# A change to a kernel

A Trainium2 kernel in raw Bass. Each change is traced through the code before it is run; then its result is given, and at the end why.

## The inputs

From the reference program:

~~~python
kernel_name = 'mk_macaron_d1_jaxref_r8_90f061'
~~~

The reference program's inputs, by name, type and shape:

~~~text
L0_attn_x: float32 [8, 1024, 128]
L0_attn_W_in: float32 [128, 772]
L0_attn_conv_w: float32 [512, 4]
L0_attn_conv_b: float32 [512]
L0_attn_dt_bias: float32 [4]
L0_attn_A_log: float32 [4]
L0_attn_D: float32 [4]
L0_attn_norm_w: float32 [256]
L0_attn_W_out: float32 [256, 128]
L0_ffn_router_w: float32 [8, 128]
L0_ffn_w_gate: float32 [8, 128, 256]
L0_ffn_w_up: float32 [8, 128, 256]
L0_ffn_w_down: float32 [8, 256, 128]
~~~

## The kernel

This version passes the check below. Parts that the changes do not touch are left out, as marked.

~~~python
import concourse.bass as bass
from concourse import mybir
from contextlib import ExitStack
P = 128
D = 128
BATCH, SEQ = 8, 1024
N = BATCH * SEQ
TILES = N // P
E = 8
H = 256
XB = 4
T = 512
HALF = TILES // 2
SLOTS = N // T + E - 1
REGION = N // 2 + T
WROW = 2 * H + 2 * D
LN_EPS = 1e-5
INNER = 2 * D
HEADS, HD = 4, 64
STATE = 128
CONV = INNER + 2 * STATE
CH = CONV // P
CONV_K = 4
ZW = INNER + HEADS
CT = SEQ // P
FLOOR = -110.0
# ... lines 27 to 29 left out
i32 = mybir.dt.int32
ALU = mybir.AluOpType
ACT = mybir.ActivationFunctionType
AX = mybir.AxisListType
ds = bass.ds
class Chain:
    def __init__(self, eng, sem, base=0):
        self.eng, self.sem, self.base, self.n = eng, sem, base, 0
    def __call__(self, ins):
        ins.then_inc(self.sem, 1)
        self.n += 1
        self.eng.wait_ge(self.sem, self.base + self.n)
def bc(ap, shape):
    return ap.broadcast_to(shape)
def build(nc, io, out):
    ctx = ExitStack()
    with ctx:
        def sb(name, shape, dt=fp32):
            return ctx.enter_context(nc.sbuf_tensor(name, shape, dt))
        def sem(name):
            return ctx.enter_context(nc.semaphore(name))
        banks = [ctx.enter_context(nc.psum_tensor(f"bank{i}", [P, 512], fp32)) for i in range(8)]
# ... lines 52 to 57 left out
        after = sb("after", [P, P])
        ones = sb("ones", [P, P])
# ... lines 60 to 64 left out
        zeros = sb("zeros", [P, T // P * D])
        slot_no = sb("slot_no", [P, SLOTS])
        rw_sb = sb("rw_sb", [D, E])
# ... lines 68 to 74 left out
        w_dram = nc.dram_tensor("w_split", (E * P, 2 * WROW), fp32, kind="Internal").ap()
        xd_dram = [nc.dram_tensor(f"x_dispatched{h}", (E * REGION, D), fp32, kind="Internal").ap() for h in range(2)]
        yd_dram = [nc.dram_tensor(f"y_dispatched{h}", (SLOTS * T, D), fp32, kind="Internal").ap() for h in range(2)]
        class MixerWeights:
            STEPS = CONV_K + 2
            def __init__(self, tb):
                self.w_in = tb("w_in", [D, ZW + CONV])
                self.cw = tb("conv_w_rows", [D, CONV_K, CONV])
                self.scaled = tb("w_scaled", [D, CONV])
                self.norm_w = tb("norm_w", [P, 2])
                self.s_in = sem("mixer_weights_in")
                self.s_a = sem("mixer_a_exp")
                self.s_al = sem("mixer_a_clamped")
                self.s_chain = sem("mixer_weights_chain")
            def load(self, sp):
                for to, of in ((self.w_in[:], io["W_in"]), (self.cw[:], io["conv_wT"].partition_broadcast(P)),
                               (conv_b[:], io["conv_bT"]), (w_out[:], io["W_out"].rearrange("(c p) d -> p c d", p=P)),
                               (self.norm_w[:], io["norm_wT"]), (dt_bias[:], io["dt_bias"].partition_broadcast(P)),
                               (neg_a[:], io["A_log"].partition_broadcast(P)), (d_skip[:], io["D"].partition_broadcast(P))):
                    sp.dma_start(to, of).then_inc(self.s_in, 16)
            def start(self, dve):
                self.c = Chain(dve, self.s_chain)
                dve.wait_ge(self.s_in, 16 * 8)
            def split(self, high, low, of):
                self.c(nc.vector.tensor_copy(high, of))
                self.c(nc.vector.tensor_tensor(low, of, high.bitcast(fp32), ALU.subtract))
            def dve(self, dve, step):
                c = self.c
                if step < CONV_K:
                    c(nc.vector.tensor_tensor(self.scaled[:], self.w_in[:, INNER:INNER + CONV], self.cw[:, step, :], ALU.mult))
                    self.split(wc[0][:, step, :], wc[1][:, step, :], self.scaled[:])
                elif step == CONV_K:
                    for to, of in ((slice(0, INNER), slice(0, INNER)), (slice(INNER, ZW), slice(INNER + CONV, ZW + CONV))):
                        self.split(wz[0][:, to], wz[1][:, to], self.w_in[:, of])
                else:
                    for k in range(2):
                        c(nc.vector.tensor_scalar(w_out[:, k, :], w_out[:, k, :], self.norm_w[:, k:k + 1], None, ALU.mult))
                    nc.vector.tensor_scalar(neg_a[:], neg_a[:], 88.0, None, ALU.min).then_inc(self.s_al, 1)
            def act_end(self, act):
                act.wait_ge(self.s_al, 1)
                nc.scalar.activation(neg_a[:], neg_a[:], ACT.Exp).then_inc(self.s_a, 1)
            def dve_end(self, dve):
                dve.wait_ge(self.s_a, 1)
                self.c(nc.vector.tensor_scalar(neg_a[:], neg_a[:], -1.0, None, ALU.mult))
        class Setup:
            def __init__(self, tb):
                self.w_raw = tb("w_raw", [P, 2, WROW])
                self.w_two = [tb(f"w_two{i}", [P, 2 * WROW], f32r) for i in range(2)]
                self.s_x = [sem(f"x_loaded{b}") for b in range(BATCH // 2)]
                self.s_rw = sem("router_loaded")
                self.s_const = sem("constants_made")
                self.s_raw = [sem("raw_loaded0"), sem("raw_loaded1")]
                self.s_high = sem("weights_high")
                self.s_split = sem("weights_split")
                self.s_wst = [sem("weights_stored0"), sem("weights_stored1")]
            def sp(self, sp):
                for b in range(BATCH):
                    sp.dma_start(x_sb[:, CT * b:CT * b + CT, :],
                                 io["x"][b * SEQ:(b + 1) * SEQ, :].rearrange("(t p) d -> p t d", p=P)).then_inc(self.s_x[b // 2], 16)
                    if b == 0:
                        sp.dma_start(rw_sb[:], io["router_wT"]).then_inc(self.s_rw, 16)
                mixer_weights.load(sp)
                for e in range(E):
# ... lines 138 to 144 left out
            def act(self, act, q):
                act.wait_ge(self.s_split, q + 1)
                act.dma_start(w_dram[q * P:(q + 1) * P, :], self.w_two[q % 2][:].bitcast(fp32)).then_inc(self.s_wst[q % 2], 16)
            def act_end(self, act):
                for i in range(2):
                    act.wait_ge(self.s_wst[i], 16 * E // 2)
            def dve(self, dve, e):
                dve.wait_ge(self.s_raw[e % 2], 48 * (e // 2 + 1))
                if e >= 2:
                    dve.wait_ge(self.s_wst[e % 2], 16 * (e // 2))
                w = self.w_two[e % 2]
                nc.vector.tensor_copy(w[:, 0:WROW], self.w_raw[:, e % 2, :]).then_inc(self.s_high, 1)
                dve.wait_ge(self.s_high, e + 1)
                nc.vector.tensor_tensor(w[:, WROW:], self.w_raw[:, e % 2, :], w[:, 0:WROW].bitcast(fp32),
                                        ALU.subtract).then_inc(self.s_split, 1)
            def pool(self, pool):
                c = Chain(pool, sem("constants_chain"))
                nc.gpsimd.memset(ones[:], 1.0)
                nc.gpsimd.memset(ones_bf[:], 1.0)
                nc.gpsimd.memset(ident[:], 0.0)
                nc.gpsimd.memset(earlier8[:], 1.0)
                nc.gpsimd.memset(zeros[:], 0.0)
                c(nc.gpsimd.memset(region_step[:], float(REGION)))
                up = dict(pattern=[[1, P]], base=0, channel_multiplier=-1, fill=0.0)
                down = dict(pattern=[[-1, P]], base=0, channel_multiplier=1)
                nc.gpsimd.affine_select(out=ident[:], in_=ident[:], compare_op=ALU.not_equal, fill=1.0, **down)
                nc.gpsimd.affine_select(out=before_bf[:], in_=ones_bf[:], compare_op=ALU.is_gt, **up)
                nc.gpsimd.affine_select(out=upto[:], in_=ones[:], compare_op=ALU.is_ge, **up)
                nc.gpsimd.affine_select(out=after[:], in_=ones[:], compare_op=ALU.is_gt, fill=0.0, **down)
                nc.gpsimd.affine_select(out=earlier8[:], in_=earlier8[:], compare_op=ALU.is_gt,
                                        pattern=[[1, E], [-1, E]], base=0, channel_multiplier=0, fill=0.0)
                nc.gpsimd.memset(region_step[:, 0:1], 0.0)
                for to, pattern, base in ((rank8, [[-1, E]], E), (thresh, [[T, N // 2 // T]], 0), (slot_no, [[1, SLOTS]], 0),
                                          (region, [[REGION, E]], 0)):
                    last = nc.gpsimd.iota(to[:], pattern=pattern, base=base, channel_multiplier=0,
                                          allow_small_or_imprecise_dtypes=True)
                c(last)
                pool.sem_inc(self.s_const, 1)
        gate = sb("gate", [P, 2, TILES])
        slot_at = sb("slot_at", [P, 2, 2, SLOTS], i32)
        row = [sb("row1", [P, TILES], i32), sb("row2", [P, TILES], i32)]
        row_y = [sb("row_y1", [P, TILES], i32), sb("row_y2", [P, TILES], i32)]
        def rsqrt(c, r, v, tmp):
            c(nc.vector.tensor_scalar(r.bitcast(i32), v.bitcast(i32), -0.5, float(0x5F3759DF), ALU.mult, ALU.add))
            for _ in range(3):
                c(nc.vector.tensor_tensor(tmp, r, r, ALU.mult))
                c(nc.vector.scalar_tensor_tensor(out=tmp, in0=tmp, scalar=-0.5, in1=v, op0=ALU.mult, op1=ALU.mult))
                c(nc.vector.scalar_tensor_tensor(out=r, in0=tmp, scalar=1.5, in1=r, op0=ALU.add, op1=ALU.mult))
        def scatter(t, sent):
            for k in range(2):
                nc.gpsimd.indirect_dma_start(out=xd_dram[t // HALF], in_=xn_sb[:, t, :], in_offset=None,
                                             out_offset=bass.IndirectOffsetOnAxis(ap=row[k][:, t:t + 1], axis=0)
                                             ).then_inc(sent, 16)
        def gather(t, to, back):
            for k in range(2):
                nc.gpsimd.indirect_dma_start(out=to[k][:], out_offset=None, in_=yd_dram[t // HALF],
                                             in_offset=bass.IndirectOffsetOnAxis(ap=row_y[k][:, t:t + 1], axis=0)
                                             ).then_inc(back, 16)
        class Combine:
            s_back = [sem(f"rows_back{i}") for i in range(4)]
            s_one = sem("first_added")
            s_both = sem("both_added")
            def __init__(self, tb, layer):
                self.shift = TILES * layer
                self.y_in = [[tb(f"y_in{i}{k}", [P, D]) for k in range(2)] for i in range(4)]
            def wait_done(self, eng, tiles):
                eng.wait_ge(self.s_both, tiles + self.shift)
            def pool(self, pool, t):
                n = t + self.shift
                if n >= 4:
                    pool.wait_ge(self.s_both, n - 3)
                gather(t, self.y_in[n % 4], self.s_back[n % 4])
            def dve(self, dve, t):
                n = t + self.shift
                dve.wait_ge(self.s_back[n % 4], 32 * (n // 4 + 1))
                y = self.y_in[n % 4]
                nc.vector.scalar_tensor_tensor(out=x_sb[:, t, :], in0=y[0][:], scalar=gate[:, 0, t:t + 1],
                                               in1=x_sb[:, t, :], op0=ALU.mult, op1=ALU.add).then_inc(self.s_one, 1)
                dve.wait_ge(self.s_one, n + 1)
                nc.vector.scalar_tensor_tensor(out=x_sb[:, t, :], in0=y[1][:], scalar=gate[:, 1, t:t + 1],
                                               in1=x_sb[:, t, :], op0=ALU.mult, op1=ALU.add).then_inc(self.s_both, 1)
        def route(tag):
            with ExitStack() as tmp:
                tb = lambda name, shape, dt=fp32: tmp.enter_context(nc.sbuf_tensor(f"{tag}_{name}", shape, dt))
                route_in(tag, tb, Setup(tb) if tag == "r1" else None)
        def route_in(tag, tb, setup):
            G = 8
            Q = TILES // G
            QH = Q // 2
# ... lines 234 to 279 left out
            with nc.Block() as block:
                @block.vector
                def _(dve):
# ... lines 283 to 334 left out
                    def slots(h):
# ... lines 336 to 341 left out
                        c(nc.vector.tensor_tensor(cmp8t[:], bc(count[:].unsqueeze(2), ns), bc(thresh[:].unsqueeze(1), ns), ALU.is_gt))
                        c(nc.vector.tensor_reduce(need[:], cmp8t[:], AX.X, ALU.add))
                        c(nc.vector.tensor_reduce(total[:], need[:], AX.X, ALU.add))
                        c(nc.vector.tensor_tensor(cmp8[:], bc(need[:].unsqueeze(1), [P, E, E]), earlier8[:], ALU.mult))
                        c(nc.vector.tensor_reduce(first[:], cmp8[:], AX.X, ALU.add))
                        c(nc.vector.scalar_tensor_tensor(out=offset[:], in0=first[:], scalar=-float(T), in1=region[:],
                                                         op0=ALU.mult, op1=ALU.add))
# ... lines 349 to 389 left out
                def _(act):
                    def norm(q):
                        i = q % 2
                        act.wait_ge(s_ms, q + 1)
                        for j in range(G):
                            last = nc.scalar.activation(xn_sb[:, G * q + j, :], x_sb[:, G * q + j, :], ACT.Identity,
                                                        bias=shift[:, i, j:j + 1], scale=rstd[:, i, j:j + 1])
                        last.then_inc(s_xn, 1)
                    def xT_copy(q):
                        if q >= 2:
                            act.wait_ge(s_lg, q - 1)
                        for h in range(2):
                            act.wait_ge(s_tr, 2 * q + h + 1)
                            nc.scalar.activation(xT[q % 2][:, 512 * h:512 * h + 512], b_x[q % 2][h][:], ACT.Copy
                                                 ).then_inc(s_xT, 1)
                    if setup:
                        act.wait_ge(setup.s_x[0], 32)
                    norm(0)
                    norm(1)
                    xT_copy(0)
                    for q in range(Q):
                        if q + 1 < Q:
                            xT_copy(q + 1)
                        if q + 2 < Q:
                            if setup:
                                act.wait_ge(setup.s_x[(q + 2) // 2], 32)
                            norm(q + 2)
                        if setup and q >= 1:
                            setup.act(act, q - 1)
                    if setup:
                        setup.act(act, Q - 1)
                    act.wait_ge(s_selb, Q)
                    nc.scalar.activation(gate[:], best[:], ACT.Sigmoid).then_inc(s_gt, 1)
                    if setup:
                        setup.act_end(act)
                @block.tensor
                def _(pe):
                    def turn(q):
                        pe.wait_ge(s_xn, q + 1)
                        for h in range(2):
                            if q >= 2:
                                pe.wait_ge(s_xT, 2 * (q - 2) + h + 1)
                            for j in range(4):
                                last = pe.transpose(b_x[q % 2][h][:, j * P:(j + 1) * P], xn_sb[:, G * q + 4 * h + j, :], ident[:])
                            last.then_inc(s_tr, 1)
                    def logits(q):
                        pe.wait_ge(s_xT, 2 * q + 2)
                        if q >= 2:
                            pe.wait_ge(s_selb, q - 1)
                        for j in range(G):
                            last = pe.matmul(b_l[q % 2][:, j * E:(j + 1) * E], xT[q % 2][:, j * P:(j + 1) * P], rw_sb[:],
                                             start=True, stop=True)
                        last.then_inc(s_lg, 1)
                    def counts(q):
                        pe.wait_ge(s_selb, q + 1)
                        if q >= 2:
                            pe.wait_ge(s_row, q - 1)
                        if q == QH:
                            pe.wait_ge(s_tread, 1)
                        s = selb[q % 2]
                        out3 = b_p[q % 2][:, 0:G * E]
                        pe.matmul(out3, before_bf[:], s[:].rearrange("p t e -> p (t e)"), start=True, stop=False)
                        if q % QH:
                            pe.matmul(out3.rearrange("p (t e) -> p t e", e=E), ones_bf[:],
                                      bc(carry[q % 2][:].unsqueeze(1), [P, G, E]), start=False, stop=False)
                        for j in range(G - 1):
                            last = pe.matmul(b_p[q % 2][:, (j + 1) * E:G * E].rearrange("p (t e) -> p t e", e=E), ones_bf[:],
                                             bc(s[:, j:j + 1, :], [P, G - 1 - j, E]), start=False, stop=(j == G - 2))
                        last.then_inc(s_cnt, 1)
                    if setup:
                        pe.wait_ge(setup.s_const, 1)
                        pe.wait_ge(setup.s_rw, 16)
                    turn(0)
                    turn(1)
                    logits(0)
                    for q in range(Q):
                        if q + 1 < Q:
                            logits(q + 1)
                        counts(q)
                        if q % QH == QH - 1:
                            pe.wait_ge(s_row, q + 1)
                            pe.matmul(b_p[0][:, G * E:G * E + E], ones_bf[:], carry[(q + 1) % 2][:], start=True,
                                      stop=True).then_inc(s_total, 1)
                        if q + 2 < Q:
                            turn(q + 2)
                @block.gpsimd
                def _(pool):
                    if setup:
                        setup.pool(pool)
                    for t in range(HALF):
                        if t % G == 0:
                            pool.wait_ge(s_row, t // G + 1)
                        scatter(t, s_sent)
                    pool.wait_ge(s_sent, 16 * 2 * HALF)
                @block.sync
                def _(sp):
                    if setup:
                        setup.sp(sp)
                    for h in range(2):
                        sp.wait_ge(s_pad, h + 1)
                        for e in range(E):
                            at_e = sp.value_load(pad_at[0:1, h, e:e + 1], min_val=0, max_val=E * REGION - T)
                            sp.dma_start(xd_dram[h][ds(at_e, T), :].rearrange("(p j) d -> p (j d)", p=P),
                                         zeros[:]).then_inc(s_pw, 16)
                    sp.wait_ge(s_pw, 16 * 2 * E)
        def experts(tag, besides):
            with ExitStack() as tmp:
                experts_in(tag, besides, lambda name, shape, dt=fp32: tmp.enter_context(nc.sbuf_tensor(f"{tag}_{name}", shape, dt)))
        def experts_in(tag, besides, tb):
# ... lines 499 to 524 left out
            combine = Combine(tb, int(tag == "f2"))
            yd = [y.rearrange("(t p j) d -> t p j d", p=P, j=4) for y in yd_dram]
            TOTAL = 2 * SLOTS
            LAST = TOTAL - 1
            COMBINE = SLOTS + 4
            b_x, b_g, b_u, b_d, b_o = banks[0], banks[1:3], banks[3:5], banks[5], banks[6]
            with nc.Block() as block:
                @block.sync
                def _(sp):
                    def load(t, s):
                        h, n = divmod(t, SLOTS)
                        if t == SLOTS:
                            sp.wait_ge(s_sent, 16 * 2 * HALF)
                        at = sp.value_load(slot_at[0:1, h, 1, n:n + 1], min_val=0, max_val=E * REGION - T)
                        sp.dma_start(xr[s][:], xd_dram[h][ds(at, T), :].rearrange("(p j) d -> p j d", p=P)).then_inc(s_xr[s], 16)
                    def load_weights(t):
                        if t >= 3:
                            sp.wait_ge(s_dn, t - 2)
                        h, n = divmod(t, SLOTS)
                        at = sp.value_load(slot_at[0:1, h, 0, n:n + 1], min_val=0, max_val=(E - 1) * P)
                        sp.dma_start(w_slot[t % 3][:].bitcast(fp32), w_dram[ds(at, P), :]).then_inc(s_w[t % 3], 16)
                    def store(t, s):
                        sp.wait_ge(s_yr, t + 1)
                        sp.dma_start(yd[t // SLOTS][t % SLOTS], yr[s][:]).then_inc(s_yo[s], 16)
                    for t in range(XB):
                        load(t, t)
                        if t < 3:
                            load_weights(t)
                    for t in range(XB, TOTAL + XB + 2):
                        if t < TOTAL:
                            sp.wait_ge(s_tr, t - XB + 1)
                            load(t, t % XB)
                        if t - 1 < TOTAL:
                            load_weights(t - 1)
                        if t >= XB + 2:
                            store(t - XB - 2, t % 2)
                    for s in range(2):
                        sp.wait_ge(s_yo[s], 16 * ((TOTAL + 1 - s) // 2))
                @block.gpsimd
                def _(pool):
                    for t in range(HALF, TILES):
                        scatter(t, s_sent)
                    pool.wait_ge(s_sent, 16 * 2 * HALF)
                    for s in range(2):
                        pool.wait_ge(s_yo[s], 16 * ((SLOTS + 1 - s) // 2))
                    for t in range(HALF):
                        combine.pool(pool, t)
                @block.tensor
                def _(pe):
                    def turn(t):
                        s = t % XB
                        pe.wait_ge(s_xr[s], 16 * (t // XB + 1))
                        if not isinstance(t, int) or t >= 1:
                            pe.wait_ge(s_xl, t)
                        for j in range(4):
                            last = pe.transpose(b_x[:, j * P:(j + 1) * P], xr[s][:, j, :], ident[:])
                        last.then_inc(s_tr, 1)
                    def gate_up(t, s, half, later):
                        w = w_slot[t % 3]
                        pe.wait_ge(s_w[t % 3], 16 * (t // 3 + 1))
                        pe.wait_ge(s_xl, t + 1)
                        for c in range(2):
                            if later:
                                pe.wait_ge(s_hf, 2 * t - 1 + c)
                            for bank, at in ((b_g[c], c * P), (b_u[c], H + c * P)):
                                high, low = w[:, at:at + P], w[:, WROW + at:WROW + at + P]
                                pe.matmul(bank[:], high, xh[s][:], start=True, stop=False)
                                pe.matmul(bank[:], high, xl[s][:], start=False, stop=False)
                                last = pe.matmul(bank[:], low, xh[s][:], start=False, stop=True)
                            last.then_inc(s_gu, 1)
                    def down(t, s, later):
                        w = w_slot[t % 3]
                        if later:
                            pe.wait_ge(s_oT, t)
                        for c in range(2):
                            pe.wait_ge(s_hl, 2 * t + c + 1)
                            at = 2 * H + c * D
                            high, low = w[:, at:at + D], w[:, WROW + at:WROW + at + D]
                            pe.matmul(b_d[:], high, hh[s][c][:], start=(c == 0), stop=False)
                            pe.matmul(b_d[:], high, hl[s][c][:], start=False, stop=False)
                            last = pe.matmul(b_d[:], low, hh[s][c][:], start=False, stop=(c == 1))
                        last.then_inc(s_dn, 1)
                    def turn_out(t, later):
                        pe.wait_ge(s_oT, t + 1)
                        if later:
                            pe.wait_ge(s_yr, t)
                        for j in range(4):
                            last = pe.transpose(b_o[:, j * P:(j + 1) * P], oT[t % 2][:, j * P:(j + 1) * P], ident[:])
                        last.then_inc(s_ot, 1)
                    turn(0)
                    for t in range(TOTAL):
                        s = t % 2
                        if t < LAST:
                            turn(t + 1)
                        gate_up(t, s, t // 2, t >= 1)
                        if t >= 1:
                            down(t - 1, 1 - s, t >= 2)
                        if t >= 2:
                            turn_out(t - 2, t >= 3)
                    down(LAST, LAST % 2, True)
                    turn_out(LAST - 1, True)
                    turn_out(LAST, True)
                @block.scalar
                def _(act):
                    def x_high(t, s, later):
                        act.wait_ge(s_tr, t + 1)
                        if later:
                            act.wait_ge(s_gu, 2 * t - 2)
                        nc.scalar.activation(xh[s][:], b_x[:], ACT.Copy).then_inc(s_xh, 1)
                    def silu(t, later):
                        for c in range(2):
                            act.wait_ge(s_gu, 2 * t + c + 1)
                            if later:
                                act.wait_ge(s_hf, 2 * t - 1 + c)
                            nc.scalar.activation(sg[c][:], b_g[c][:], ACT.Silu).then_inc(s_sg, 1)
                    def down_copy(t):
                        act.wait_ge(s_dn, t + 1)
                        if t >= 2:
                            act.wait_ge(s_ot, t - 1)
                        nc.scalar.activation(oT[t % 2][:], b_d[:], ACT.Copy).then_inc(s_oT, 1)
                    def out_copy(t, s, later2):
                        act.wait_ge(s_ot, t + 1)
                        if later2:
                            act.wait_ge(s_yo[s], later2)
                        nc.scalar.activation(yr[s][:].rearrange("p j d -> p (j d)"), b_o[:], ACT.Copy).then_inc(s_yr, 1)
                    x_high(0, 0, False)
                    for t in range(TOTAL):
                        s = t % 2
                        if t < LAST:
                            x_high(t + 1, 1 - s, t + 1 >= 2)
                        silu(t, t >= 1)
                        if t >= 1:
                            down_copy(t - 1)
                        if t >= 2:
                            out_copy(t - 2, s, 16 * ((t - 2) // 2))
                    down_copy(LAST)
                    out_copy(LAST - 1, 1 - LAST % 2, 16 * ((LAST - 1) // 2))
                    out_copy(LAST, LAST % 2, 16 * (LAST // 2))
                    if besides:
                        besides.act_end(act)
                @block.vector
                def _(dve):
                    def x_low(t, s):
                        dve.wait_ge(s_xh, t + 1)
                        nc.vector.tensor_tensor(xl[s][:], b_x[:], xh[s][:].bitcast(fp32), ALU.subtract).then_inc(s_xl, 1)
                    def hidden(t, s, later):
                        for c in range(2):
                            dve.wait_ge(s_sg, 2 * t + c + 1)
                            if t >= 1:
                                dve.wait_ge(s_hl, 2 * t + c - 1)
                            nc.vector.tensor_tensor(hf[c][:], sg[c][:], b_u[c][:], ALU.mult).then_inc(s_hf, 1)
                        if later:
                            dve.wait_ge(s_dn, t - 1)
                        for c in range(2):
                            dve.wait_ge(s_hf, 2 * t + c + 1)
                            nc.vector.tensor_copy(hh[s][c][:], hf[c][:]).then_inc(s_hh, 1)
                        for c in range(2):
                            dve.wait_ge(s_hh, 2 * t + c + 1)
                            nc.vector.tensor_tensor(hl[s][c][:], hf[c][:], hh[s][c][:].bitcast(fp32),
                                                    ALU.subtract).then_inc(s_hl, 1)
                    x_low(0, 0)
                    if besides:
                        besides.start(dve)
                    for t in range(TOTAL):
                        s = t % 2
                        if t < LAST:
                            x_low(t + 1, 1 - s)
                        hidden(t, s, t >= 2)
                        if besides and 2 <= t < 2 + besides.STEPS:
                            besides.dve(dve, t - 2)
                        if 0 <= t - COMBINE < HALF // 2:
                            for n in range(2):
                                combine.dve(dve, 2 * (t - COMBINE) + n)
                    combine.wait_done(dve, HALF)
                    if besides:
                        besides.dve_end(dve)
        def mixer(tmp):
            def tb(name, shape, dt=fp32):
                return tmp.enter_context(nc.sbuf_tensor(name, shape, dt))
# ... lines 704 to 777 left out
            B = BATCH
            groups = [(k, h) for h in range(2) for k in range(CH)]
            CONVS = [[(1, 3)], [(1, 4)], [(1, 5)], [(1, 6)], [(1, 7)], [], [(2, 0), (2, 1)], [(2, 2)]]
            ZSTEPS = CT // 2
            AHEAD = 2 * CT + 4
            with nc.Block() as block:
                @block.gpsimd
                def _(pool):
                    nc.gpsimd.memset(xTb[0][:, 0:4].bitcast(fp32), 0.0).then_inc(s_zz, 1)
                    nc.gpsimd.memset(xTb[1][:, 0:4].bitcast(fp32), 0.0).then_inc(s_zz, 1)
                    def mask(t):
                        b, c = divmod(t, CT)
                        pool.wait_ge(s_da, b + 1)
                        if t >= 2:
                            pool.wait_ge(s_sg, t - 1)
                        nc.gpsimd.tensor_tensor(dam[t % 2][:], bc(da[b % 2][:, c, :].unsqueeze(2), [P, HEADS, P]),
                                                bc(upto[:].unsqueeze(1), [P, HEADS, P]), ALU.mult).then_inc(s_dm, 1)
                    def skip(t):
                        pool.wait_ge(s_tc, t + 1)
                        if t >= 2:
                            pool.wait_ge(s_y, t - 1)
                        nc.gpsimd.tensor_tensor(xsd[t % 2][:], tok[t % 2][:, 0:INNER].rearrange("p (h d) -> p h d", d=HD),
                                                bc(d_skip[:].unsqueeze(2), [P, HEADS, HD]), ALU.mult).then_inc(s_xd, 1)
                    mask(0)
                    skip(0)
                    for t in range(TILES):
                        if t + 1 < TILES:
                            mask(t + 1)
                            skip(t + 1)
                        if HALF <= t + AHEAD + 2 < TILES:
                            combine.pool(pool, t + AHEAD + 2)
                @block.tensor
                def _(pe):
                    def turn(b):
                        for h in range(2):
                            pe.wait_ge(s_xn, 2 * b + h + 1)
                            if b or h:
                                pe.wait_ge(s_ce, 8 * b)
                            for j in range(4):
                                last = pe.transpose(b_acc[h][:, j * P:(j + 1) * P], xn_sb[:, CT * b + 4 * h + j, :], ident[:])
                            last.then_inc(s_tr, 1)
                    def conv(b, g, first_tap=0, last_tap=CONV_K - 1):
                        n = 8 * b + g
                        k, h = groups[g]
                        if first_tap == 0:
                            pe.wait_ge(s_xl, 2 * b + 2)
                            if g >= 2:
                                pe.wait_ge(s_ce, n - 1)
# ... lines 826 to 833 left out
                    def zdt(b, c):
                        n = CT * b + c
                        pe.wait_ge(s_xl, 2 * b + 2)
                        z_bank_free(pe)
                        at = 4 + P * c
# ... lines 839 to 843 left out
                    def z_bank_free(pe):
                        if used[0]:
                            pe.wait_ge(s_zc, used[0])
                        if used[1]:
                            pe.wait_ge(s_q2, used[1])
                    def front(t):
                        b, c = divmod(t, CT)
# ... lines 851 to 860 left out
                        pe.matmul(b_tok[:, at + HEADS:at + 2 * HEADS], ones[:], da[b % 2][:, c, :], start=True,
                                  stop=True).then_inc(s_tk, 1)
                        if t >= 1:
                            pe.wait_ge(s_gm, t)
                        pe.matmul(b_g[:, 0:P], cs[2][:, cols], cs[3][:, cols], start=True, stop=True).then_inc(s_g, 1)
                        pe.wait_ge(s_dm, t + 1)
                        pe.matmul(b_seg[:], after[:], dam[t % 2][:].rearrange("p h i -> p (h i)"), start=True,
# ... lines 868 to 935 left out
                    def x_high(b):
                        for h in range(2):
                            act.wait_ge(s_tr, 2 * b + h + 1)
                            if b:
                                act.wait_ge(s_z, CT * b)
                                act.wait_ge(s_cv, 8 * b)
                            nc.scalar.activation(xTb[0][:, 4 + 512 * h:516 + 512 * h], b_acc[h][:], ACT.Copy).then_inc(s_xh, 1)
                    def norm(b, h):
                        act.wait_ge(s_lv, b + 1)
                        for t in range(CT * b + 4 * h, CT * b + 4 * h + 4):
                            last = nc.scalar.activation(xn_sb[:, t, :], x_sb[:, t, :], ACT.Identity,
                                                        bias=shb[:, t % CT:t % CT + 1], scale=rsb[:, t % CT:t % CT + 1])
                        last.then_inc(s_xn, 1)
# ... lines 949 to 956 left out
                    def z_copy(b, c):
                        act.wait_ge(s_z, CT * b + c + 1)
                        nc.scalar.activation(zr[b % 2][:, c, :], b_z[:, 0:ZW], ACT.Copy).then_inc(s_zc, 1)
# ... lines 960 to 967 left out
                    def dt_exp(b):
                        act.wait_ge(s_d0, b + 1)
                        nc.scalar.activation(e2[:], e1[:], ACT.Exp, scale=-1.0).then_inc(s_d1, 1)
# ... lines 971 to 993 left out
                    def out_copy(t):
                        b, c = divmod(t, CT)
                        act.wait_ge(s_o, t + 1)
                        nc.scalar.activation(ob[b % 2][:, c, :], b_z[:, 0:D], ACT.Copy).then_inc(s_oc, 1)
                        if t >= 1:
                            act.wait_ge(s_q2, t)
                        nc.scalar.activation(junk2[:], b_z[:, 0:D], ACT.Square,
                                             accum_out=ssq2[b % 2][:, c:c + 1]).then_inc(s_q2, 1)
# ... lines 1002 to 1063 left out
                    def x_low(b):
                        for h in range(2):
                            dve.wait_ge(s_xh, 2 * b + h + 1)
                            cols = slice(4 + 512 * h, 516 + 512 * h)
                            nc.vector.tensor_tensor(xTb[1][:, cols], b_acc[h][:], xTb[0][:, cols].bitcast(fp32),
                                                    ALU.subtract).then_inc(s_xl, 1)
# ... lines 1070 to 1195 left out
                def _(pool):
                    for t in range(HALF, TILES):
                        combine.pool(pool, t)
                @block.vector
                def _(dve):
                    for t in range(HALF, TILES):
                        combine.dve(dve, t)
                @block.sync
                def _(sp):
                    for b in range(BATCH):
                        combine.wait_done(sp, CT * (b + 1))
                        sp.dma_start(out[b * SEQ:(b + 1) * SEQ, :].rearrange("(t p) d -> p t d", p=P),
                                     x_sb[:, CT * b:CT * b + CT, :]).then_inc(s_out, 16)
                    sp.wait_ge(s_out, 16 * BATCH)
        with ExitStack() as tmp:
            mixer_weights = MixerWeights(lambda name, shape, dt=fp32: tmp.enter_context(nc.sbuf_tensor(name, shape, dt)))
# ... lines 1212 to 1218 left out
_INS = ['x', 'router_wT', 'w_gate', 'w_up', 'w_down', 'W_in', 'conv_wT', 'conv_bT', 'dt_bias', 'A_log', 'D', 'norm_wT', 'W_out']
def kernel(**inputs):
# ... lines 1221 to 1231 left out
    for name in _INS:
        a = np.ascontiguousarray(given[name])
        arrays[f"in_{name}_dram"] = a
        io[name] = nc.dram_tensor(f"in_{name}_dram", a.shape, mybir.dt.from_np(a.dtype), kind="ExternalInput").ap()
    out = nc.dram_tensor("out_dram", (N, D), fp32, kind="ExternalOutput").ap()
# ... lines 1237 to 1240 left out
~~~

## The check

Each version is built for the chip and then run in the instruction-level simulator with its race detector on. The run must end, and the outputs must be finite and agree with the reference within bounds. A version can fail by a data race, a semaphore race, a deadlock, NaN or inf, wrong values, a read of memory that it has not written, or a refusal by the build. The simulator fills memory that was never written with NaN and refuses most reads of bytes that still belong to an earlier tile.

## Change 1, to the kernel above

~~~diff
--- before.py
+++ after.py
@@ -181,6 +181,7 @@
                 c(last)
                 pool.sem_inc(self.s_const, 1)
         gate = sb("gate", [P, 2, TILES])
+        slots_used = sb("slots_used", [P, 2], i32)
         slot_at = sb("slot_at", [P, 2, 2, SLOTS], i32)
         row = [sb("row1", [P, TILES], i32), sb("row2", [P, TILES], i32)]
         row_y = [sb("row_y1", [P, TILES], i32), sb("row_y2", [P, TILES], i32)]
@@ -342,6 +343,7 @@
                         c(nc.vector.tensor_tensor(cmp8t[:], bc(count[:].unsqueeze(2), ns), bc(thresh[:].unsqueeze(1), ns), ALU.is_gt))
                         c(nc.vector.tensor_reduce(need[:], cmp8t[:], AX.X, ALU.add))
                         c(nc.vector.tensor_reduce(total[:], need[:], AX.X, ALU.add))
+                        c(nc.vector.tensor_copy(slots_used[:, h:h + 1], total[:]))
                         c(nc.vector.tensor_tensor(cmp8[:], bc(need[:].unsqueeze(1), [P, E, E]), earlier8[:], ALU.mult))
                         c(nc.vector.tensor_reduce(first[:], cmp8[:], AX.X, ALU.add))
                         c(nc.vector.scalar_tensor_tensor(out=offset[:], in0=first[:], scalar=-float(T), in1=region[:],
@@ -525,39 +527,67 @@
             combine = Combine(tb, int(tag == "f2"))
             yd = [y.rearrange("(t p j) d -> t p j d", p=P, j=4) for y in yd_dram]
             TOTAL = 2 * SLOTS
+            MIN_SLOTS = N // T
             LAST = TOTAL - 1
             COMBINE = SLOTS + 4
             b_x, b_g, b_u, b_d, b_o = banks[0], banks[1:3], banks[3:5], banks[5], banks[6]
+            class Used:
+                def __init__(self, eng):
+                    self.eng = eng
+                    self.used = [eng.alloc_register(f"{tag}_used{h}") for h in range(2)]
+                    for h in range(2):
+                        eng.reg_load(self.used[h], slots_used[0:1, h:h + 1])
+                def __call__(self, t, piece):
+                    h, n = divmod(t, SLOTS)
+                    if n < MIN_SLOTS:
+                        piece(True)
+                        return
+                    with self.eng.If_cmp(self.used[h], n, "IS_GT"):
+                        piece(True)
+                    with self.eng.Else():
+                        piece(False)
             with nc.Block() as block:
                 @block.sync
                 def _(sp):
-                    def load(t, s):
+                    used = Used(sp)
+                    def load(t, real):
                         h, n = divmod(t, SLOTS)
+                        s = t % XB
+                        if t >= XB:
+                            sp.wait_ge(s_tr, t - XB + 1)
                         if t == SLOTS:
                             sp.wait_ge(s_sent, 16 * 2 * HALF)
-                        at = sp.value_load(slot_at[0:1, h, 1, n:n + 1], min_val=0, max_val=E * REGION - T)
-                        sp.dma_start(xr[s][:], xd_dram[h][ds(at, T), :].rearrange("(p j) d -> p j d", p=P)).then_inc(s_xr[s], 16)
-                    def load_weights(t):
+                        if real:
+                            at = sp.value_load(slot_at[0:1, h, 1, n:n + 1], min_val=0, max_val=E * REGION - T)
+                            sp.dma_start(xr[s][:], xd_dram[h][ds(at, T), :].rearrange("(p j) d -> p j d", p=P)).then_inc(s_xr[s], 16)
+                        else:
+                            sp.sem_inc(s_xr[s], 16)
+                    def load_weights(t, real):
+                        h, n = divmod(t, SLOTS)
                         if t >= 3:
                             sp.wait_ge(s_dn, t - 2)
-                        h, n = divmod(t, SLOTS)
-                        at = sp.value_load(slot_at[0:1, h, 0, n:n + 1], min_val=0, max_val=(E - 1) * P)
-                        sp.dma_start(w_slot[t % 3][:].bitcast(fp32), w_dram[ds(at, P), :]).then_inc(s_w[t % 3], 16)
-                    def store(t, s):
+                        if real:
+                            at = sp.value_load(slot_at[0:1, h, 0, n:n + 1], min_val=0, max_val=(E - 1) * P)
+                            sp.dma_start(w_slot[t % 3][:].bitcast(fp32), w_dram[ds(at, P), :]).then_inc(s_w[t % 3], 16)
+                        else:
+                            sp.sem_inc(s_w[t % 3], 16)
+                    def store(t, real):
                         sp.wait_ge(s_yr, t + 1)
-                        sp.dma_start(yd[t // SLOTS][t % SLOTS], yr[s][:]).then_inc(s_yo[s], 16)
+                        if t >= 2:
+                            sp.wait_ge(s_yo[t % 2], 16 * (t // 2))
+                        of = yr[t % 2][:] if real else zeros[:].rearrange("p (j d) -> p j d", d=D)
+                        sp.dma_start(yd[t // SLOTS][t % SLOTS], of).then_inc(s_yo[t % 2], 16)
                     for t in range(XB):
-                        load(t, t)
+                        load(t, True)
                         if t < 3:
-                            load_weights(t)
+                            load_weights(t, True)
                     for t in range(XB, TOTAL + XB + 2):
                         if t < TOTAL:
-                            sp.wait_ge(s_tr, t - XB + 1)
-                            load(t, t % XB)
+                            used(t, lambda real: load(t, real))
                         if t - 1 < TOTAL:
-                            load_weights(t - 1)
+                            used(t - 1, lambda real: load_weights(t - 1, real))
                         if t >= XB + 2:
-                            store(t - XB - 2, t % 2)
+                            used(t - XB - 2, lambda real: store(t - XB - 2, real))
                     for s in range(2):
                         sp.wait_ge(s_yo[s], 16 * ((TOTAL + 1 - s) // 2))
                 @block.gpsimd
@@ -571,125 +601,149 @@
                         combine.pool(pool, t)
                 @block.tensor
                 def _(pe):
-                    def turn(t):
+                    def turn(t, real=True):
                         s = t % XB
                         pe.wait_ge(s_xr[s], 16 * (t // XB + 1))
                         if not isinstance(t, int) or t >= 1:
                             pe.wait_ge(s_xl, t)
+                        if not real:
+                            pe.sem_inc(s_tr, 1)
+                            return
                         for j in range(4):
                             last = pe.transpose(b_x[:, j * P:(j + 1) * P], xr[s][:, j, :], ident[:])
                         last.then_inc(s_tr, 1)
-                    def gate_up(t, s, half, later):
+                    def gate_up(t, s, later, real):
                         w = w_slot[t % 3]
                         pe.wait_ge(s_w[t % 3], 16 * (t // 3 + 1))
                         pe.wait_ge(s_xl, t + 1)
                         for c in range(2):
                             if later:
                                 pe.wait_ge(s_hf, 2 * t - 1 + c)
+                            if not real:
+                                pe.sem_inc(s_gu, 1)
+                                continue
                             for bank, at in ((b_g[c], c * P), (b_u[c], H + c * P)):
                                 high, low = w[:, at:at + P], w[:, WROW + at:WROW + at + P]
                                 pe.matmul(bank[:], high, xh[s][:], start=True, stop=False)
                                 pe.matmul(bank[:], high, xl[s][:], start=False, stop=False)
                                 last = pe.matmul(bank[:], low, xh[s][:], start=False, stop=True)
                             last.then_inc(s_gu, 1)
-                    def down(t, s, later):
+                    def down(t, s, later, real):
                         w = w_slot[t % 3]
                         if later:
                             pe.wait_ge(s_oT, t)
                         for c in range(2):
                             pe.wait_ge(s_hl, 2 * t + c + 1)
+                            if not real:
+                                continue
                             at = 2 * H + c * D
                             high, low = w[:, at:at + D], w[:, WROW + at:WROW + at + D]
                             pe.matmul(b_d[:], high, hh[s][c][:], start=(c == 0), stop=False)
                             pe.matmul(b_d[:], high, hl[s][c][:], start=False, stop=False)
                             last = pe.matmul(b_d[:], low, hh[s][c][:], start=False, stop=(c == 1))
-                        last.then_inc(s_dn, 1)
-                    def turn_out(t, later):
+                        if real:
+                            last.then_inc(s_dn, 1)
+                        else:
+                            pe.sem_inc(s_dn, 1)
+                    def turn_out(t, later, real):
                         pe.wait_ge(s_oT, t + 1)
                         if later:
                             pe.wait_ge(s_yr, t)
+                        if not real:
+                            pe.sem_inc(s_ot, 1)
+                            return
                         for j in range(4):
                             last = pe.transpose(b_o[:, j * P:(j + 1) * P], oT[t % 2][:, j * P:(j + 1) * P], ident[:])
                         last.then_inc(s_ot, 1)
+                    used = Used(pe)
                     turn(0)
-                    for t in range(TOTAL):
-                        s = t % 2
+                    for t in range(TOTAL + 2):
                         if t < LAST:
-                            turn(t + 1)
-                        gate_up(t, s, t // 2, t >= 1)
-                        if t >= 1:
-                            down(t - 1, 1 - s, t >= 2)
+                            used(t + 1, lambda real: turn(t + 1, real))
+                        if t <= LAST:
+                            used(t, lambda real: gate_up(t, t % 2, t >= 1, real))
+                        if 1 <= t <= LAST + 1:
+                            used(t - 1, lambda real: down(t - 1, (t - 1) % 2, t >= 2, real))
                         if t >= 2:
-                            turn_out(t - 2, t >= 3)
-                    down(LAST, LAST % 2, True)
-                    turn_out(LAST - 1, True)
-                    turn_out(LAST, True)
+                            used(t - 2, lambda real: turn_out(t - 2, t >= 3, real))
                 @block.scalar
                 def _(act):
-                    def x_high(t, s, later):
+                    def run(real, signal, *args):
+                        if real:
+                            nc.scalar.activation(*args).then_inc(signal, 1)
+                        else:
+                            act.sem_inc(signal, 1)
+                    def x_high(t, s, later, real=True):
                         act.wait_ge(s_tr, t + 1)
                         if later:
                             act.wait_ge(s_gu, 2 * t - 2)
-                        nc.scalar.activation(xh[s][:], b_x[:], ACT.Copy).then_inc(s_xh, 1)
-                    def silu(t, later):
+                        run(real, s_xh, xh[s][:], b_x[:], ACT.Copy)
+                    def silu(t, later, real):
                         for c in range(2):
                             act.wait_ge(s_gu, 2 * t + c + 1)
                             if later:
                                 act.wait_ge(s_hf, 2 * t - 1 + c)
-                            nc.scalar.activation(sg[c][:], b_g[c][:], ACT.Silu).then_inc(s_sg, 1)
-                    def down_copy(t):
+                            run(real, s_sg, sg[c][:], b_g[c][:], ACT.Silu)
+                    def down_copy(t, real):
                         act.wait_ge(s_dn, t + 1)
                         if t >= 2:
                             act.wait_ge(s_ot, t - 1)
-                        nc.scalar.activation(oT[t % 2][:], b_d[:], ACT.Copy).then_inc(s_oT, 1)
-                    def out_copy(t, s, later2):
+                        run(real, s_oT, oT[t % 2][:], b_d[:], ACT.Copy)
+                    def out_copy(t, s, later2, real):
                         act.wait_ge(s_ot, t + 1)
                         if later2:
                             act.wait_ge(s_yo[s], later2)
-                        nc.scalar.activation(yr[s][:].rearrange("p j d -> p (j d)"), b_o[:], ACT.Copy).then_inc(s_yr, 1)
+                        run(real, s_yr, yr[s][:].rearrange("p j d -> p (j d)"), b_o[:], ACT.Copy)
+                    used = Used(act)
                     x_high(0, 0, False)
-                    for t in range(TOTAL):
-                        s = t % 2
+                    for t in range(TOTAL + 2):
                         if t < LAST:
-                            x_high(t + 1, 1 - s, t + 1 >= 2)
-                        silu(t, t >= 1)
-                        if t >= 1:
-                            down_copy(t - 1)
+                            used(t + 1, lambda real: x_high(t + 1, (t + 1) % 2, t >= 1, real))
+                        if t <= LAST:
+                            used(t, lambda real: silu(t, t >= 1, real))
+                        if 1 <= t <= LAST + 1:
+                            used(t - 1, lambda real: down_copy(t - 1, real))
                         if t >= 2:
-                            out_copy(t - 2, s, 16 * ((t - 2) // 2))
-                    down_copy(LAST)
-                    out_copy(LAST - 1, 1 - LAST % 2, 16 * ((LAST - 1) // 2))
-                    out_copy(LAST, LAST % 2, 16 * (LAST // 2))
+                            used(t - 2, lambda real: out_copy(t - 2, t % 2, 16 * ((t - 2) // 2), real))
                     if besides:
                         besides.act_end(act)
                 @block.vector
                 def _(dve):
-                    def x_low(t, s):
+                    def x_low(t, s, real=True):
                         dve.wait_ge(s_xh, t + 1)
+                        if not real:
+                            dve.sem_inc(s_xl, 1)
+                            return
                         nc.vector.tensor_tensor(xl[s][:], b_x[:], xh[s][:].bitcast(fp32), ALU.subtract).then_inc(s_xl, 1)
-                    def hidden(t, s, later):
+                    def run(real, signal, ins):
+                        if real:
+                            ins().then_inc(signal, 1)
+                        else:
+                            dve.sem_inc(signal, 1)
+                    def hidden(t, s, later, real):
                         for c in range(2):
                             dve.wait_ge(s_sg, 2 * t + c + 1)
                             if t >= 1:
                                 dve.wait_ge(s_hl, 2 * t + c - 1)
-                            nc.vector.tensor_tensor(hf[c][:], sg[c][:], b_u[c][:], ALU.mult).then_inc(s_hf, 1)
+                            run(real, s_hf, lambda: nc.vector.tensor_tensor(hf[c][:], sg[c][:], b_u[c][:], ALU.mult))
                         if later:
                             dve.wait_ge(s_dn, t - 1)
                         for c in range(2):
                             dve.wait_ge(s_hf, 2 * t + c + 1)
-                            nc.vector.tensor_copy(hh[s][c][:], hf[c][:]).then_inc(s_hh, 1)
+                            run(real, s_hh, lambda: nc.vector.tensor_copy(hh[s][c][:], hf[c][:]))
                         for c in range(2):
                             dve.wait_ge(s_hh, 2 * t + c + 1)
-                            nc.vector.tensor_tensor(hl[s][c][:], hf[c][:], hh[s][c][:].bitcast(fp32),
-                                                    ALU.subtract).then_inc(s_hl, 1)
+                            run(real, s_hl, lambda: nc.vector.tensor_tensor(hl[s][c][:], hf[c][:], hh[s][c][:].bitcast(fp32),
+                                                                           ALU.subtract))
+                    used = Used(dve)
                     x_low(0, 0)
                     if besides:
                         besides.start(dve)
                     for t in range(TOTAL):
                         s = t % 2
                         if t < LAST:
-                            x_low(t + 1, 1 - s)
-                        hidden(t, s, t >= 2)
+                            used(t + 1, lambda real: x_low(t + 1, 1 - s, real))
+                        used(t, lambda real: hidden(t, s, t >= 2, real))
                         if besides and 2 <= t < 2 + besides.STEPS:
                             besides.dve(dve, t - 2)
                         if 0 <= t - COMBINE < HALF // 2:
~~~

### Trace

1. Hunks in diff order.
- Hunk 1: new SBUF `slots_used` [P, 2] i32, 8 bytes per partition.
- Hunk 2: in `slots(h)`, a chained DVE `tensor_copy` from `total` to `slots_used[:, h:h + 1]`.
- Hunk 3, top: `MIN_SLOTS = N // T`; class `Used` with two registers per engine, `If_cmp` and `Else`.
- Hunk 3, sync: `load`, `load_weights` and `store` take `real`. The skipped form raises `s_xr`, `s_w` by 16, or stores `zeros` to `yd`. `store` gains a wait on `s_yo`.
- Hunk 4, tensor: the four pieces take `real`; skipped forms use `pe.sem_inc` on `s_tr`, `s_gu`, `s_dn`, `s_ot`. The tail is folded into `range(TOTAL + 2)`.
- Hunk 4, scalar: `act.sem_inc` on `s_xh`, `s_sg`, `s_oT`, `s_yr`.
- Hunk 4, vector: `dve.sem_inc` on `s_xl`, `s_hf`, `s_hh`, `s_hl`.

2. Constants. N = 8192, T = 512, `SLOTS` = 16 + 7 = 23, `TOTAL` = 46, `LAST` = 45. Can a used slot be skipped? Each half has 4096 tokens scattered to two rows, 8192 rows, so at least 16 slots are in use and `n < MIN_SLOTS` is always real. With eight experts the sum of the round-ups is at most 23. For n ≥ 16, `IS_GT` of the count against n is right: count 20 makes n = 0..19 real and 20, 21, 22 skipped. Partly filled last slots make skipped slots ordinary for such data.

3. Who writes `slots_used`? `slots(h)` writes column h inside the chain `c`, after `total` has been completed and waited for. It runs for h = 0 and 1 in the routing block, while `Used` reads in the later experts block, as `slot_at` is read there by `sp.value_load`. The value is a small whole number, exact through fp32 to int32. The body of `slots` is partly left out, but the new column itself has its writer. The new tensor is 8 bytes, small growth.

4. Counts on sync. For t = 4: `load` waits `s_tr` ≥ 1, then `s_xr[0]` goes to 32; `turn(4)` waits 16 * 2 = 32. For skipped t = 22: waits `s_tr` ≥ 19, so `turn(18)` is over, which needed the previous load of `s_xr[2]`. No older DMA increment on that semaphore is in flight, and the plain 16 is ordered. For `s_w`, `s_dn` ≥ t - 2 means `down(t - 3)` is over, after its weights landed. Closed by `sp.wait_ge(s_dn, t - 2)`.

5. `store`. Tile 22 skipped: waits `s_yr` ≥ 23, then `s_yo[0]` ≥ 176, eleven stores (0..20 even), then the zeros store makes 192. Pool waits 16 * ((23 + 1) // 2) = 192. `zeros` is [P, 512], viewed [P, 4, 128], filled by Pool in `Setup.pool` before the first route block ends. Shapes fit `yd[h][n]`. Final values 16 * 23 are reached for both s.

6. Tail loops. PE at t = 46: `down(45, 1)`, then `turn_out(44)`; at t = 47: `turn_out(45)`. ACT at t = 46: `down_copy(45)`, `out_copy(44, 0, 352)`; at 47: `out_copy(45, 1, 352)`. These equal the old tail. The lambdas are called at once, so late binding of `t` does no harm. Every skipped piece keeps all its waits and raises the same amounts, so no count is missing and no cycle appears.

7. What does a bare `sem_inc` prove? The Trainium skill's PSUM page states that a semaphore increment on a sequencer-only instruction waits only until prior engine instructions are dispatched, not completed. So each skipped piece must be tested: is the previous real increment of the same semaphore already complete?
- `s_tr`: `turn(t)` waits `s_xl` ≥ t, so `x_low(t - 1)` and hence transposes t - 1 are done. Ordered.
- `s_dn`: `down(t)` waits `s_oT` ≥ t, so `down_copy(t - 1)` is done, after `down(t - 1)`. Ordered.
- `s_ot`: `turn_out(t)` waits `s_yr` ≥ t. Ordered.
- `s_xh`: waits `s_tr` ≥ t + 1, which follows `s_xl` ≥ t. Ordered.
- `s_oT`, `s_yr`: `down(t)` waited `s_oT` ≥ t, `turn_out(t)` waited `s_yr` ≥ t. Ordered.
- `s_xl`: follows from `s_xh` and `s_tr`. Ordered.
- `s_hf`, `s_hh`: the previous tile's pair was waited on by the same engine. `s_hl`: the c = 1 wait `s_hl` ≥ 2t precedes the first `s_hl` increment of tile t. Ordered.

8. `s_gu` remains. Take tile 19 real and tile 20 skipped. `gate_up(19)` raises `s_gu` to 39 at c = 0 and to 40 at c = 1, each on a last matmul. `gate_up(20)`, c = 0, runs `pe.wait_ge(s_hf, 2 * t - 1 + c)`, which is `s_hf` ≥ 39, then `pe.sem_inc(s_gu, 1)`. `s_hf` = 39 is the product of tile 19, c = 0, which needs `s_sg` ≥ 39, which needs `s_gu` ≥ 39. Nothing there involves the c = 1 matmuls of tile 19.

9. Does another PE wait between the two close it? After `gate_up(19)` come `down(18)` (waits `s_oT` ≥ 18, `s_hl` ≥ 37, 38), `turn_out(17)` (`s_oT` ≥ 18, `s_yr` ≥ 17), `turn(21)` (`s_xr`, `s_xl` ≥ 21) and then `s_w` and `s_xl` ≥ 21. `s_xl` = 21 is `x_low(20)`, which DVE issues before `hidden(19)`; it needs `x_high(20)`, with `act.wait_ge(s_gu, 38)`, tile 18's pair. `s_w` for tile 20 needs `s_dn` ≥ 18, which is `down(17)`. None reaches `s_gu` = 40.

10. So two increments can take `s_gu` from 39 to 40: the c = 1 matmul of tile 19 and the bare increment of tile 20. The waiter is `silu(19)`, c = 1: `act.wait_ge(s_gu, 2 * t + c + 1)` = 40. It may be released by the bare one while `b_g[1]` is still being accumulated. Before the change both increments sat on matmuls, which complete in program order by the TensorE page, so 40 had one meaning.

11. `s_sg` has the same shape. `silu(19)`, c = 1 raises it to 40 on completion. For skipped tile 20, c = 0, ACT waits `s_gu` ≥ 41 and `s_hf` ≥ 39, then `act.sem_inc(s_sg, 1)`. Neither wait needs the c = 1 silu of tile 19 to have completed. `hidden(19)`, c = 1 waits `s_sg` ≥ 40 and can be met by either, and then reads `sg[1]`. Second instance.

12. Remaining data hazards: `zeros` is only read in the experts block; `xr`, `w_slot`, `yr`, `oT`, `b_d` and `b_o` keep their waits, ordered by step 7. The return from skipped tile 22 to real tile 23 is guarded: `gate_up(23)` waits `s_hf` ≥ 45 and 46.

13. Weighing. Counts, indices and skip decision are sound, so values would be right if every increment meant completion. The forecast is a semaphore race at the first real-to-skipped boundary, on `s_gu` and then `s_sg`; a PSUM data race on `b_g[1]` would be its consequence. The doubt is whether the detector takes a bare increment as following the engine's earlier work.

Verdict before the run: it fails with a semaphore race (chance of passing: 30 in 100).

### Result

The version failed with a semaphore race.

~~~text
SemaphoreRace: PE (I-4840) increments semaphore 148:f1_gate_up from 38 to 39 and is not ordered after Activation (I-6510)'s wait for it >= 38, which can be met by PE (I-4766) (incremented it to 38) and also by this update: on hardware the wait may pass after either.
~~~

## Trying a fix

Steps 8 to 10 found this, one tile later: PE I-4766 ends real tile 18 (38), I-4840 is skipped tile 19's bare `s_gu` increment (39), and Activation I-6510 waits for 38. Step 11 adds `s_sg`. Both need the preceding increment completed before the bare one.

~~~diff
--- before.py
+++ after.py
@@ -621,4 +621,5 @@
                                 pe.wait_ge(s_hf, 2 * t - 1 + c)
                             if not real:
+                                pe.wait_ge(s_gu, 2 * t + c)
                                 pe.sem_inc(s_gu, 1)
                                 continue
@@ -684,4 +685,6 @@
                             if later:
                                 act.wait_ge(s_hf, 2 * t - 1 + c)
+                            if not real:
+                                act.wait_ge(s_sg, 2 * t + c)
                             run(real, s_sg, sg[c][:], b_g[c][:], ACT.Silu)
                     def down_copy(t, real):
~~~

For skipped tile 19, PE now waits for `s_gu` = 38 and ACT for `s_sg` = 38 before raising them, so each bare increment follows the completed ones. Both waits name counts that the same engine's earlier instructions reach, so they add no cycle and change no total. The other bare increments keep the ordering found in step 7. The remaining risk is a second fault in the skipped pieces or the register branches that this message hid. Chance of passing: 85 in 100.

The patched version passed the check.

The run confirms the two added waits together. The patched version was not run on a chip, and neither wait was tested alone, so the need for the `s_sg` wait rests on the code. It is a cure: all skipping stays, and the bare increments now follow completed work. What it gives up is letting PE or ACT run past that point before its preceding increment lands. The waits at c = 1 add nothing, since the bare increment at c = 0 already meets them.

## Why change 1 failed

The deciding rule is in the Trainium skill's PSUM page: an increment on a sequencer-only instruction follows dispatch, not completion. Before the change each `s_gu` increment sat on a matmul, and matmuls complete in program order. A chip could be harmed too: `silu` could read `b_g[1]` while it is still accumulated, giving wrong data or a PSUM collision. That harm is not run.

The trace in hindsight. Steps 8 to 10 decided it, with step 7 supplying the rule; their example lies one tile after the pair that the message names. The result settles step 13's doubt: the detector does not order a bare increment behind the engine's earlier matmuls or other engine instructions unless some wait or an explicit drain has shown them complete. Step 11's second fault, on `s_sg`, is named by no message. The patched version mends it in the same try, so the runs do not show whether it would have been reported. Step 3 rested partly on left-out lines of `slots`.

To carry over. When a branch replaces engine instructions by bare `sem_inc` calls on the same semaphore, check for each one that the previous engine-attached increment is already known complete through some wait or an explicit drain, or that the bare increment is ordered after every wait that it could meet early. With two increments per tile, check the c = 0 one against the preceding tile's c = 1.
